# A change to a kernel

A Trainium2 kernel in Tile for eight cores. Each change is traced through the code before it is run; then its result is given, and at the end why.

## The inputs

From the reference program:

~~~python
kernel_name = 'mk_decoder_postln_d1_seqx_r8_0d24fe'
~~~

The reference program's inputs, by name, type and shape, before any split over the cores:

~~~text
x: bfloat16 [16, 100, 128]
ctx_1024: bfloat16 [16, 1444, 128]
L0_attn_Wh: bfloat16 [128, 128]
L0_attn_bh: bfloat16 [128]
L0_attn_Wq: bfloat16 [128, 128]
L0_attn_bq: bfloat16 [128]
L0_attn_Wk: bfloat16 [128, 128]
L0_attn_bk: bfloat16 [128]
L0_attn_Wv: bfloat16 [128, 128]
L0_attn_bv: bfloat16 [128]
L0_attn_beta: bfloat16 [128]
L0_attn_ln_w: bfloat16 [128]
L0_attn_ln_b: bfloat16 [128]
L0_attn_Wo: bfloat16 [128, 128]
L0_attn_bo: bfloat16 [128]
L0_xattn_qln_g: bfloat16 [128]
L0_xattn_qln_b: bfloat16 [128]
L0_xattn_kvln_g: bfloat16 [128]
L0_xattn_kvln_b: bfloat16 [128]
L0_xattn_Wq: bfloat16 [128, 128]
L0_xattn_Wk: bfloat16 [128, 128]
L0_xattn_Wv: bfloat16 [128, 128]
L0_xattn_Wg: bfloat16 [128, 128]
L0_xattn_bg: bfloat16 [128]
L0_xattn_Wo: bfloat16 [128, 128]
L0_ffn_Wr: bfloat16 [128, 8]
L0_ffn_Wg: bfloat16 [8, 128, 512]
L0_ffn_Wu: bfloat16 [8, 128, 512]
L0_ffn_Wd: bfloat16 [8, 512, 128]
~~~

## The kernel

This version passes the check below.

~~~python
import math
import numpy as np
import ml_dtypes
import concourse.tile as tile
from concourse import bass, mybir
N_CORES = 8
NB = 2
NQ = 100
C = 128
NH = 16
KEYS = 1444
NT = 11
REM = KEYS - NT * 128
NE = 8
HID = 512
EPS = 1e-5
HALF = 8 * NQ
DEPTH_SCALE = 1.0 / math.sqrt(12)
F32 = mybir.dt.float32
BF16 = mybir.dt.bfloat16
ALU = mybir.AluOpType
ACT = mybir.ActivationFunctionType
C_ID = 0
C_M144 = 128
C_HM = C_M144 + 144
C_END = C_HM + 4
def _consts():
    a = np.zeros((128, C_END), np.float32)
    a[:, C_ID:C_ID + 128] = np.eye(128)
    j = np.arange(128)
    a[:, C_M144:C_M144 + 128] = (j[:, None] % NH) == (j[None, :] % NH)
    a[:, C_M144 + 128:C_M144 + 144] = (j[:, None] % NH) == np.arange(NH)[None, :]
    for i in range(4):
        a[:, C_HM + i] = ((j % 32) // 8) == i
    return a.astype(ml_dtypes.bfloat16)
def input_shard_spec():
    ax = ("core_a", "core_b", "hbm")
    return {"x": (ax, None, None), "ctx_1024": (ax, None, None)}
def kernel(tc, ins, outs):
    nc = tc.nc
    x, ctx, out = ins["x"], ins["ctx_1024"], outs[0]
    V, S, G, T = nc.vector, nc.scalar, nc.gpsimd, nc.tensor
    consts_d = nc.inline_tensor(_consts())
    from contextlib import ExitStack
    with ExitStack() as es:
        cp = es.enter_context(tc.sbuf_pool(name="cp", bufs=1))
        wk = es.enter_context(tc.sbuf_pool(name="wk", bufs=2))
        pp = es.enter_context(tc.sbuf_pool(name="pp", bufs=4))
        ps = es.enter_context(tc.psum_pool(name="ps", bufs=2))
        def row(name):
            return ins[name][:].unsqueeze(0)
        def col(name):
            return ins[name][:].unsqueeze(1)
        xs = cp.tile([NQ, NB, C], BF16, name="xs")
        nc.sync.dma_start(out=xs[:], in_=x[:, :, :].rearrange("b n c -> n b c"))
        cst = cp.tile([128, C_END], BF16, name="cst")
        S.dma_start(out=cst[:], in_=consts_d[:])
        ident = cst[:, C_ID:C_ID + 128]
        m144 = cst[:, C_M144:C_M144 + 144]
        hmask = cst[:, C_HM:C_HM + 4]
        brow = cp.tile([1, 7, 128], BF16, name="brow")
        BK, BQ, BV, BH, BETA, BO, BG = range(7)
        for i, nm in ((BK, "attn_bk"), (BV, "attn_bv"), (BQ, "attn_bq"), (BH, "attn_bh"), (BETA, "attn_beta")):
            G.dma_start(out=brow[:, i, :], in_=row("L0_" + nm))
        wkvh = cp.tile([128, 3, 128], BF16, name="wkvh")
        wq = cp.tile([128, 128], BF16, name="wq")
        xw = cp.tile([128, 5, 128], BF16, name="xw")
        XQ, XK, XV, XG, XO = range(5)
        cx = cp.tile([128, 23, C], BF16, name="cx")
        wo = cp.tile([128, 128], BF16, name="wo")
        lnw_b = cp.tile([NQ, 128], BF16, name="lnw_b")
        lnb_b = cp.tile([NQ, 128], BF16, name="lnb_b")
        lncol = cp.tile([128, 4], BF16, name="lncol")
        def load_ctx(b, t0, n, eng):
            s0 = 12 * b + t0
            eng.dma_start(out=cx[:, s0:s0 + n, :],
                          in_=ctx[b, 128 * t0:128 * (t0 + n), :].rearrange("(p t) d -> p t d", t=n))
        V.memset(cx[:, 11, :], 0.0)
        nc.sync.dma_start(out=wkvh[:, 0, :], in_=ins["L0_attn_Wk"][:, :])
        nc.sync.dma_start(out=wq[:], in_=ins["L0_attn_Wq"][:, :])
        nc.sync.dma_start(out=wkvh[:, 1, :], in_=ins["L0_attn_Wv"][:, :])
        load_ctx(0, 0, 4, nc.sync)
        nc.sync.dma_start(out=wkvh[:, 2, :], in_=ins["L0_attn_Wh"][:, :])
        nc.sync.dma_start(out=xw[:, XK, :], in_=ins["L0_xattn_Wk"][:, :])
        nc.sync.dma_start(out=xw[:, XQ, :], in_=ins["L0_xattn_Wq"][:, :])
        nc.sync.dma_start(out=lnw_b[:], in_=ins["L0_attn_ln_w"][:].partition_broadcast(NQ))
        nc.sync.dma_start(out=lnb_b[:], in_=ins["L0_attn_ln_b"][:].partition_broadcast(NQ))
        nc.sync.dma_start(out=xw[:, XV, :], in_=ins["L0_xattn_Wv"][:, :])
        for i, nm in enumerate(["kvln_g", "kvln_b", "qln_g", "qln_b"]):
            G.dma_start(out=lncol[:, i:i + 1], in_=col("L0_xattn_" + nm))
        G.dma_start(out=brow[:, BO, :], in_=row("L0_attn_bo"))
        G.dma_start(out=brow[:, BG, :], in_=row("L0_xattn_bg"))
        nc.sync.dma_start(out=wo[:], in_=ins["L0_attn_Wo"][:, :])
        load_ctx(0, 4, 7, nc.sync)
        nc.sync.dma_start(out=xw[:, XG, :], in_=ins["L0_xattn_Wg"][:, :])
        nc.sync.dma_start(out=xw[:, XO, :], in_=ins["L0_xattn_Wo"][:, :])
        nc.sync.dma_start(out=cx[0:REM, 11, :], in_=ctx[0, 128 * NT:KEYS, :])
        nc.sync.dma_start(out=cx[64:64 + REM, 11, :], in_=ctx[1, 128 * NT:KEYS, :])
        load_ctx(1, 0, 11, nc.sync)
        wr = cp.tile([128, NE], BF16, name="wr")
        nc.sync.dma_start(out=wr[:], in_=ins["L0_ffn_Wr"][:, :])
        wg = cp.tile([128, NE, HID], BF16, name="wg")
        wu = cp.tile([128, NE, HID], BF16, name="wu")
        wd = cp.tile([128, NE, HID], BF16, name="wd")
        for h in range(2):
            e = slice(4 * h, 4 * h + 4)
            nc.sync.dma_start(out=wg[:, e, :], in_=ins["L0_ffn_Wg"][e].rearrange("e c h -> c e h"))
            nc.sync.dma_start(out=wu[:, e, :], in_=ins["L0_ffn_Wu"][e].rearrange("e c h -> c e h"))
            nc.sync.dma_start(out=wd[:, e, :].rearrange("p e (t c) -> p e t c", t=4),
                              in_=ins["L0_ffn_Wd"][e].rearrange("e (p t) c -> p e t c", t=4))
        ones = cp.tile([1, 2 * NQ], BF16, name="ones")
        V.memset(ones[:], 1.0)
        vo = cp.tile([NQ, NB, 144], BF16, name="vo")
        V.memset(vo[:, :, 128:144], 1.0)
        tw = cp.tile([1, 4], F32, name="tw")
        S.activation(tw[:, 0:1], ones[:, 0:1], ACT.Sigmoid)
        vext = cp.tile([128, 24, NH, 9], BF16, name="vext")
        V.memset(vext[:, 0:11, :, 8], 1.0)
        V.memset(vext[:, 12:23, :, 8], 1.0)
        for s_, k0 in ((11, 0), (23, 64)):
            G.memset(vext[:, s_, :, :], 0.0)
            G.memset(vext[k0:k0 + REM, s_, :, 8], 1.0)
        xhT = cp.tile([128, 23, 128], BF16, name="xhT")
        neghalf = cp.tile([128, 4], F32, name="neghalf")
        V.memset(neghalf[:], -0.5)
        epsc = cp.tile([128, 2], F32, name="epsc")
        V.memset(epsc[:, 0:1], EPS)
        V.memset(epsc[:, 1:2], EPS * EPS / (1.0 + EPS))
        Pb = [cp.tile([128, HALF + 28], BF16, name="P%d" % i) for i in range(4)]
        for i in range(4):
            G.memset(Pb[i][:, HALF:HALF + 28], 0.0)
        def psm(nm="mm", shape=(128, 512), dt=F32):
            return ps.tile(list(shape), dt, name=nm, tag="mm", bufs=3)
        def pss():
            return ps.tile([128, 2, 512], F32, name="ss", tag="ss")
        def bn(src, nm):
            st = wk.tile([NQ, 6], F32, name="st" + nm)
            mv = wk.tile([NQ, 2], F32, name="mv" + nm)
            V.bn_stats(st[:], src)
            V.bn_aggr(mv[:], st[:])
            return mv
        def rsqrt(dst, var, eps):
            p, n = var.shape[0], var.shape[1]
            ve = wk.tile([128, 4], F32, name="ve")
            G.tensor_scalar_add(ve[0:p, 0:n], var, eps)
            G.tensor_tensor(out=dst, in0=ve[0:p, 0:n], in1=neghalf[0:p, 0:n], op=ALU.pow)
        xT = cp.tile([128, NB, NQ], BF16, name="xT")
        ks = cp.tile([NQ, NB, 128], BF16, name="ks")
        qT = cp.tile([128, NB, NQ], BF16, name="qT")
        hw = cp.tile([NQ, NB, 128], F32, name="hw")
        hb = cp.tile([NQ, NB, 128], F32, name="hb")
        wkm = cp.tile([128, 4, 128], BF16, name="wkm")
        A = cp.tile([128, 4, 512], BF16, name="A")
        wT = cp.tile([128, 3, 128], BF16, name="wT")
        lnf = cp.tile([128, 4], F32, name="lnf")
        Us = [cp.tile([128, NH * NQ], BF16, name="U%d" % b) for b in range(NB)]
        x1s = [cp.tile([NQ, 128], F32, name="x1_%d" % b) for b in range(NB)]
        gates = [cp.tile([NQ, 128], F32, name="gate%d" % b) for b in range(NB)]
        x2s = [cp.tile([NQ, 128], F32, name="x2_%d" % b) for b in range(NB)]
        x2bs = [cp.tile([NQ, 128], BF16, name="x2b_%d" % b) for b in range(NB)]
        x2Ts = [cp.tile([128, NQ], BF16, name="x2T_%d" % b) for b in range(NB)]
        xcs = [cp.tile([128, NE, NQ], BF16, name="xc_%d" % b) for b in range(NB)]
        D = {}
        def phase_a(b):
            xb = xs[:, b, :]
            p2 = psm()
            T.matmul(p2[:, 0:144], lhsT=ks[:, b, :], rhs=vo[:, b, :], start=True, stop=True)
            M = wk.tile([128, 144], BF16, name="M")
            V.tensor_mul(M[:], p2[:, 0:144], m144)
            yield "kv"
            p3 = psm()
            T.matmul(p3[0:NQ, 0:144], lhsT=qT[:, b, :], rhs=M[:], start=True, stop=True)
            yield "num"
            r = wk.tile([NQ, 16], F32, name="rden")
            V.reciprocal(r[:], p3[0:NQ, 128:144])
            at = wk.tile([NQ, 128], F32, name="at")
            V.tensor_mul(at[:].rearrange("p (m h) -> p m h", h=NH),
                         p3[0:NQ, 0:128].rearrange("p (m h) -> p m h", h=NH),
                         r[:].unsqueeze(1).to_broadcast([NQ, 8, NH]))
            mv = bn(at[:], "a")
            rs = wk.tile([NQ, 1], F32, name="rsa")
            rsqrt(rs[:], mv[:, 1:2], EPS)
            yield "stat"
            V.scalar_tensor_tensor(at[:], in0=at[:], scalar=mv[:, 0:1], in1=hw[:, b, :],
                                   op0=ALU.subtract, op1=ALU.mult)
            yield "stt"
            if b:
                yield
            gt = wk.tile([NQ, 128], BF16, name="gt")
            V.scalar_tensor_tensor(gt[:], in0=at[:], scalar=rs[:], in1=hb[:, b, :], op0=ALU.mult, op1=ALU.add)
            yield "gt"
            if b:
                yield
            p4 = psm()
            T.matmul(p4[0:NQ, 0:128], lhsT=ones[:, 0:NQ], rhs=brow[:, BO, :], start=True, stop=False)
            pg = psm("gTp", (128, NQ), BF16)
            T.transpose(pg[:], gt[:], ident[0:NQ, 0:NQ])
            yield "T"
            gT = wk.tile([128, NQ], BF16, name="gT")
            V.tensor_copy(gT[:], pg[:])
            yield "gT"
            if b:
                yield
            T.matmul(p4[0:NQ, 0:128], lhsT=gT[:], rhs=wo[:], start=False, stop=True)
            yield "wo"
            y = wk.tile([NQ, 128], F32, name="ya")
            V.scalar_tensor_tensor(y[:], in0=p4[0:NQ, 0:128], scalar=0.0, in1=xb, op0=ALU.max, op1=ALU.add)
            mv = bn(y[:], "b")
            r2 = wk.tile([NQ, 2], F32, name="r2")
            rsqrt(r2[:, 0:1], mv[:, 1:2], EPS * EPS / (1.0 + EPS))
            rsqrt(r2[:, 1:2], mv[:, 1:2], EPS)
            yield "stat2"
            if b:
                yield
                yield
            z = wk.tile([NQ, 128], BF16, name="z")
            V.tensor_scalar(z[:], y[:], mv[:, 0:1], r2[:, 0:1], op0=ALU.subtract, op1=ALU.mult)
            yield "z"
            if b:
                yield
            pz = psm("zTp", (128, NQ), BF16)
            T.transpose(pz[:], z[:], ident[0:NQ, 0:NQ])
            yield "zT"
            qn = wk.tile([128, NQ], BF16, name="qn")
            V.tensor_scalar(qn[:], pz[:], lnf[:, 2:3], lnf[:, 3:4], op0=ALU.mult, op1=ALU.add)
            D["a", b] = (y, mv, r2, qn)
            yield "qn"
        def make_u(b):
            qn = D["a", b][3]
            U = Us[b]
            if b == 0:
                ups = []
                for gp in range(2):
                    u2 = pss()
                    for g2 in range(2):
                        g = 2 * gp + g2
                        for i in range(4):
                            T.matmul(u2[:, g2, NQ * i:NQ * i + NQ], lhsT=A[:, g, 128 * i:128 * i + 128], rhs=qn[:],
                                     start=True, stop=True)
                    ups.append(u2)
                for gp in range(2):
                    V.tensor_copy(U[:, 800 * gp:800 * gp + 400], ups[gp][:, 0, 0:400])
                    S.copy(out=U[:, 800 * gp + 400:800 * gp + 800], in_=ups[gp][:, 1, 0:400])
                yield
                return
            for g in range(4):
                up = psm()
                for i in range(4):
                    T.matmul(up[:, NQ * i:NQ * i + NQ], lhsT=A[:, g, 128 * i:128 * i + 128], rhs=qn[:],
                             start=True, stop=True)
                V.tensor_copy(U[:, 400 * g:400 * g + 400], up[:, 0:400])
                yield
        def phase_b(b):
            y, mv, r2, qn = D["a", b]
            V.tensor_scalar(x1s[b][:], y[:], mv[:, 0:1], r2[:, 1:2], op0=ALU.subtract, op1=ALU.mult)
            p6 = psm()
            T.matmul(p6[0:NQ, 0:128], lhsT=ones[:, 0:NQ], rhs=brow[:, BG, :], start=True, stop=False)
            T.matmul(p6[0:NQ, 0:128], lhsT=qn[:], rhs=wT[:, 1, :], start=False, stop=True)
            yield
            yield
            S.activation(gates[b][:], p6[0:NQ, 0:128], ACT.Tanh, scale=0.5)
            G.tensor_scalar(gates[b][:], gates[b][:], 1.0, 0.5, op0=ALU.add, op1=ALU.mult)
            yield
        groups = [(0, 4), (4, 4), (8, 4), (12, 4), (16, 4), (20, 3)]
        def pbn(gi, t):
            t0, n = groups[gi]
            if t == 0:
                D["p", gi] = (wk.tile([128, 4, 6], F32, name="cst6"), wk.tile([128, 4, 2], F32, name="cmv", bufs=3),
                              wk.tile([128, 4], F32, name="crs", bufs=3))
            if t < n:
                V.bn_stats(D["p", gi][0][:, t, :], cx[:, t0 + t, :])
        def paggr(gi):
            t0, n = groups[gi]
            st, mv, rs = D["p", gi]
            for t in range(n):
                V.bn_aggr(mv[:, t, :], st[:, t, :])
            rsqrt(rs[:, 0:n], mv[:, 0:n, 1], EPS)
        def pnorm(gi, half):
            t0, n = groups[gi]
            st, mv, rs = D["p", gi]
            if half == 0:
                D["xh", gi] = wk.tile([128, 4, 128], BF16, name="xh")
            xh = D["xh", gi]
            for t in range(2 * half, min(n, 2 * half + 2)):
                V.tensor_scalar(xh[:, t, :], cx[:, t0 + t, :], mv[:, t, 0:1], rs[:, t:t + 1],
                                op0=ALU.subtract, op1=ALU.mult)
        def ptrans(gi):
            t0, n = groups[gi]
            pt = psm("xhTp", (128, 4, 128), BF16)
            for t in range(n):
                T.transpose(pt[:, t, :], D["xh", gi][:, t, :], ident)
            V.tensor_scalar(xhT[:, t0:t0 + n, :], pt[:, 0:n, :], lnf[:, 0:1], lnf[:, 1:2],
                            op0=ALU.mult, op1=ALU.add)
            if gi == 2:
                V.memset(xhT[:, 11, REM:64], 0.0)
                V.memset(xhT[:, 11, 64 + REM:128], 0.0)
        def vproj(gi):
            t0, n = groups[gi]
            pv = psm()
            for t in range(n):
                T.matmul(pv[:, 128 * t:128 * t + 128], lhsT=xhT[:, t0 + t, :], rhs=wT[:, 0, :], start=True, stop=True)
            m = 3 if gi == 2 else n
            V.tensor_copy(vext[:, t0:t0 + m, :, 0:8],
                          pv[:, 0:128 * m].rearrange("p (t h e) -> p t h e", h=NH, e=8))
            if gi == 2:
                for s_, k0 in ((11, 0), (23, 64)):
                    V.tensor_copy(vext[k0:k0 + REM, s_, :, 0:8],
                                  pv[k0:k0 + REM, 384:512].rearrange("p (h e) -> p h e", e=8))
        SC = 1.0 / math.sqrt(8.0)
        def score(k, slot, half, parts):
            P = Pb[k % 4]
            sp = pss()
            for g2 in range(2):
                c0 = HALF * half + 400 * g2
                for (b, k0, kn) in parts:
                    T.matmul(sp[k0:k0 + kn, g2, 0:400], lhsT=xhT[:, slot, k0:k0 + kn],
                             rhs=Us[b][:, c0:c0 + 400], start=True, stop=True, tile_position=(0, k0))
            S.activation(P[:, 0:HALF].rearrange("p (g c) -> p g c", g=2), sp[:, :, 0:400], ACT.Exp, scale=SC)
        def apply(k, slot, half, parts):
            P = Pb[k % 4]
            for (b, k0, kn) in parts:
                vs = 23 if k0 else slot
                for h in range(8):
                    hh = 8 * half + h
                    T.matmul(acc[:, b, 9 * hh:9 * hh + 9], lhsT=P[:, NQ * h:NQ * h + 128],
                             rhs=vext[:, vs, hh, :], start=(k == 0 and h == 0),
                             stop=(slot == (11 if b == 0 else 22)), skip_group_check=True)
        def layernorm(y, dsts):
            mv = bn(y, "c")
            rs = wk.tile([NQ, 1], F32, name="rsc")
            rsqrt(rs[:], mv[:, 1:2], EPS)
            yield 2
            for d in dsts:
                V.tensor_scalar(d, y, mv[:, 0:1], rs[:], op0=ALU.subtract, op1=ALU.mult)
        def post_attn(b):
            t9 = acc[0:NQ, b, :].rearrange("q (h e) -> q h e", e=9)
            r = wk.tile([NQ, NH], F32, name="rx")
            V.reciprocal(r[:], t9[:, :, 8])
            yg = wk.tile([NQ, NH, 8], F32, name="yg")
            V.tensor_mul(yg[:], t9[:, :, 0:8], r[:].unsqueeze(2).to_broadcast([NQ, NH, 8]))
            yb = wk.tile([NQ, 128], BF16, name="yb")
            V.tensor_mul(yb[:], yg[:].rearrange("q h e -> q (h e)"), gates[b][:])
            yield 1
            py = psm("yTp", (128, NQ), BF16)
            T.transpose(py[:], yb[:], ident[0:NQ, 0:NQ])
            yield 0
            yT = wk.tile([128, NQ], BF16, name="yT")
            V.tensor_copy(yT[:], py[:])
            yield 1
            po = psm()
            T.matmul(po[0:NQ, 0:128], lhsT=yT[:], rhs=wT[:, 2, :], start=True, stop=True)
            yield 0
            y = wk.tile([NQ, 128], F32, name="yx")
            V.tensor_add(y[:], po[0:NQ, 0:128], x1s[b][:])
            yield from layernorm(y[:], [x2bs[b][:], x2s[b][:]])
            yield 1
        def route(b):
            px = psm("x2Tp", (128, NQ), BF16)
            T.transpose(px[:], x2bs[b][:], ident[0:NQ, 0:NQ])
            yield 0
            V.tensor_copy(x2Ts[b][:], px[:])
            yield 1
            pr = psm()
            T.matmul(pr[0:NQ, 0:NE], lhsT=x2Ts[b][:], rhs=wr[:], start=True, stop=True)
            yield 0
            mx = wk.tile([NQ, 8], F32, name="mx")
            V.max(mx[:], pr[0:NQ, 0:NE])
            nm = wk.tile([NQ, 1], F32, name="nmx")
            V.tensor_scalar(nm[:], mx[:, 0:1], mx[:, 1:2], -0.5, op0=ALU.add, op1=ALU.mult)
            mk = wk.tile([NQ, NE], F32, name="mk")
            V.tensor_scalar(mk[:], pr[0:NQ, 0:NE], mx[:, 1:2], 0.5 * DEPTH_SCALE, op0=ALU.is_ge, op1=ALU.mult)
            yield 1
            th = wk.tile([NQ, NE], F32, name="th")
            S.activation(th[:], pr[0:NQ, 0:NE], ACT.Tanh, bias=nm[:])
            yield 1
            cw = wk.tile([NQ, NE], BF16, name="cw")
            V.scalar_tensor_tensor(cw[:], in0=th[:], scalar=1.0, in1=mk[:], op0=ALU.add, op1=ALU.mult)
            dg = wk.tile([NQ, NE, NQ], BF16, name="dg")
            for k in range(2):
                V.tensor_mul(dg[:, 4 * k:4 * k + 4, :], ident[0:NQ, 0:NQ].unsqueeze(1).to_broadcast([NQ, 4, NQ]),
                             cw[:, 4 * k:4 * k + 4].unsqueeze(2).to_broadcast([NQ, 4, NQ]))
                yield 1
                pc = psm()
                T.matmul(pc[:, 0:400], lhsT=x2bs[b][:], rhs=dg[:, 4 * k:4 * k + 4, :].rearrange("q e n -> q (e n)"),
                         start=True, stop=True)
                yield 0
                dst = xcs[b][:, 4 * k:4 * k + 4, :].rearrange("c e n -> c (e n)")
                if b == 1:
                    S.copy(out=dst, in_=pc[:, 0:400])
                else:
                    V.tensor_copy(dst, pc[:, 0:400])
                yield 1
        def lagged(g):
            for lag in g:
                for _ in range((lag or 0) + 1):
                    yield
        mine = [cp.tile([NQ, C], BF16, name="mine%d" % b) for b in range(NB)]
        def ffn(b):
            xT2, xc = x2Ts[b], xcs[b]
            po = psm("facc")
            hs = {}
            def gu(e):
                pgu = pss()
                for t in range(4):
                    T.matmul(pgu[:, 0, NQ * t:NQ * t + NQ], lhsT=wg[:, e, t::4], rhs=xT2[:], start=True, stop=True)
                for t in range(4):
                    T.matmul(pgu[:, 1, NQ * t:NQ * t + NQ], lhsT=wu[:, e, t::4], rhs=xc[:, e, :], start=True, stop=True)
                sg = wk.tile([128, 400], BF16, name="sg")
                S.activation(sg[:], pgu[:, 0, 0:400], ACT.Silu)
                hh = wk.tile([128, 400], BF16, name="hh")
                V.tensor_mul(hh[:], sg[:], pgu[:, 1, 0:400])
                hs[e] = hh
            def down(e):
                for t in range(4):
                    T.matmul(po[0:NQ, 0:128], lhsT=hs[e][:, NQ * t:NQ * t + NQ], rhs=wd[:, e, 128 * t:128 * t + 128],
                             start=(e == 0 and t == 0), stop=(e == NE - 1 and t == 3))
            for e in range(NE):
                gu(e)
                yield
                if e:
                    down(e - 1)
            yield
            down(NE - 1)
            y = wk.tile([NQ, 128], F32, name="yf")
            V.tensor_add(y[:], po[0:NQ, 0:128], x2s[b][:])
            yield from layernorm(y[:], [mine[b][:]])
            yield
        def weights_a():
            G.tensor_mul(wkm[:], xw[:, XK, :].unsqueeze(1).to_broadcast([128, 4, 128]),
                         hmask.unsqueeze(2).to_broadcast([128, 4, 128]))
            G.tensor_copy(lnf[:], lncol[:])
            G.tensor_scalar_mul(lnf[:, 2:3], lnf[:, 2:3], (1.0 + EPS) ** -0.5)
        def weights_b():
            pas = []
            for gp in range(2):
                pa = pss()
                for g2 in range(2):
                    g = 2 * gp + g2
                    T.matmul(pa[:, g2, :], lhsT=xw[32 * g:32 * g + 32, XQ, :],
                             rhs=wkm[32 * g:32 * g + 32, :, :].rearrange("p i d -> p (i d)"),
                             start=True, stop=True, tile_position=(32 * g, 0))
                pas.append(pa)
            for gp in range(2):
                S.copy(out=A[:, 2 * gp:2 * gp + 2, :], in_=pas[gp][:])
        def weights_c():
            pt = psm("wTp", (128, 3, 128), BF16)
            for k, i in enumerate((XV, XG, XO)):
                T.transpose(pt[:, k, :], xw[:, i, :], ident)
            S.copy(out=wT[:], in_=pt[:])
        def pull(g, n=1):
            for _ in range(n):
                if next(g, "end") == "end":
                    return
        def chain(*gs):
            for g in gs:
                yield from g
        man = es.enter_context(tc.manual_schedule())
        ptx = psm("xTp", (128, NB, NQ), BF16)
        for b in range(NB):
            T.transpose(ptx[:, b, :], xs[:, b, :], ident[0:NQ, 0:NQ])
        V.tensor_copy(xT[:], ptx[:])
        pkv = [pss() for b in range(NB)]
        def proj(b, i, wi, rows):
            o = pkv[b][0:NQ, 0 if i < 2 else 1, 128 * (i % 2):128 * (i % 2) + 128]
            T.matmul(o, lhsT=xT[:, b, :], rhs=wkvh[:, wi, :], start=True, stop=False)
            for j, rr in enumerate(rows):
                T.matmul(o, lhsT=ones[:, 0:NQ], rhs=brow[:, rr, :], start=False, stop=(j == len(rows) - 1))
            return o
        ko = proj(0, 0, 0, [BK])
        S.activation(ks[:, 0, :], ko, ACT.Sigmoid)
        vp = psm("vp")
        T.matmul(vp[0:NQ, 0:128], lhsT=xT[:, 0, :], rhs=wkvh[:, 1, :], start=True, stop=False)
        T.matmul(vp[0:NQ, 0:128], lhsT=ones[:, 0:NQ], rhs=brow[:, BV, :], start=False, stop=True)
        V.tensor_copy(vo[:, 0, 0:128], vp[0:NQ, 0:128])
        pq = psm("pq")
        T.matmul(pq[:, 0:200], lhsT=wq[:], rhs=xT[:].rearrange("c b q -> c (b q)"), start=True, stop=False)
        T.matmul(pq[:, 0:200], lhsT=brow[:, BQ, :], rhs=ones[:], start=False, stop=True)
        S.activation(qT[:].rearrange("c b q -> c (b q)"), pq[:, 0:200], ACT.Sigmoid)
        a0 = phase_a(0)
        pull(a0)
        k1 = proj(1, 0, 0, [BK])
        S.activation(ks[:, 1, :], k1, ACT.Sigmoid)
        weights_a()
        S.activation(tw[:, 1:2], epsc[0:1, 0:1], ACT.Tanh)
        pbn(0, 0)
        pull(a0)
        h0 = proj(0, 3, 2, [BH, BETA])
        pull(a0)
        v1 = proj(1, 2, 1, [BV])
        S.copy(out=vo[:, 1, 0:128], in_=v1)
        V.tensor_mul(hw[:, 0, :], h0, lnw_b[:])
        pull(a0)
        V.tensor_mul(hb[:, 0, :], h0, lnb_b[:])
        h1 = proj(1, 3, 2, [BH, BETA])
        weights_c()
        pbn(0, 1)
        pull(a0)
        pull(a0)
        pbn(0, 2)
        pbn(0, 3)
        pull(a0)
        pull(a0)
        weights_b()
        paggr(0)
        pull(a0)
        V.tensor_mul(hw[:, 1, :], h1, lnw_b[:])
        V.tensor_mul(hb[:, 1, :], h1, lnb_b[:])
        pbn(1, 0)
        pbn(1, 1)
        pull(a0)
        pull(a0)
        pnorm(0, 0)
        pull(a0)
        pnorm(0, 1)
        for _ in make_u(0):
            pass
        ptrans(0)
        a1 = phase_a(1)
        pull(a1)
        pbn(1, 2)
        pbn(1, 3)
        paggr(1)
        acc = ps.tile([128, 2, 144], F32, name="acc", tag="acc", bufs=1)
        steps = []
        for t in range(NT):
            for half in range(2):
                steps.append((t, half, [(0, 0, 128)]))
        for half in range(2):
            steps.append((11, half, [(0, 0, 64), (1, 64, 64)]))
        for t in range(NT):
            for half in range(2):
                steps.append((12 + t, half, [(1, 0, 128)]))
        streamB = chain(a1, make_u(1))
        b0, b1 = phase_b(0), phase_b(1)
        streamC = lagged(chain(post_attn(0), route(0)))
        for k, st in enumerate(steps):
            score(k, *st)
            if k >= 2:
                apply(k - 2, *steps[k - 2])
            if k == 0:
                vproj(0)
            pull(streamB)
            if 3 <= k < 6:
                pull(b0)
            if 25 <= k < 28:
                pull(b1)
            for g in range(1, 6):
                j = k - 8 * g
                if g > 1 and -14 <= j < -10:
                    pbn(g, j + 14)
                if g > 1 and j == -10:
                    paggr(g)
                if j in (-7, -6):
                    pnorm(g, j + 7)
                if j == -4:
                    ptrans(g)
                if j == -1:
                    vproj(g)
            if k >= 26:
                pull(streamC)
        for k in (44, 45):
            apply(k, *steps[k])
        pull(streamB, 100)
        pull(streamC, 100)
        S.activation(tw[:, 3:4], epsc[0:1, 0:1], ACT.Silu)
        f0 = ffn(0)
        c1 = chain(post_attn(1), route(1))
        pull(c1)
        for _ in range(14):
            pull(f0)
            pull(c1)
        pull(c1, 100)
        pull(f0, 100)
        f1 = ffn(1)
        pull(f1, 100)
        every = [cp.tile([NQ, N_CORES, C], BF16, name="every%d" % b) for b in range(NB)]
        for b in range(NB):
            with tc.collective(replica_groups=[list(range(8))], shared_outs=[every[b][:]], sems=1) as cc:
                (recv,) = cc.sems
                cc.remote_dma_broadcast_einops(every[b][:], mine[b][:], remote_sem=recv, repeat="R p f -> S p R f")
                cc.wait_inc(recv, 16, acquire=[every[b][:]])
            nc.sync.dma_start(out=out[b::2, :, :].rearrange("r n c -> n r c"), in_=every[b][:])
~~~

## The check

Each version is built for the chip and then run in the instruction-level simulator with its race detector on. The run must end, and the outputs must be finite and agree with the reference within bounds. A version can fail by a data race, a semaphore race, a deadlock, NaN or inf, wrong values, a read of memory that it has not written, or a refusal by the build. The simulator fills memory that was never written with NaN and refuses most reads of bytes that still belong to an earlier tile. Tile gives a tile its slot at its first write; tiles of one tag take their slots in the order in which the code first writes them, while other ready work may be reordered; a deadlock over slots is found when the kernel is built. The race detector takes semaphore waits and drains, with what follows from them, as order. Queue order serves between TensorE's matmuls and transposes, except in the row-tile case below; on another engine it does not order a compute instruction's write after an earlier compute instruction's read, whatever the distance. It also counts as data races, when nothing orders them, two engines on one PSUM bank and 32-partition quadrant, reads included; two matmuls from different row tiles of one tiling mode into one bank and quadrant; and two Pool instructions in which different Q7 cores both read or both write the same 16 partitions, the cores being counted from each operand's start partition. A wait on an engine's compute instruction covers its earlier compute instructions. Most reads of SBUF or PSUM bytes last written under another tensor's name are refused, padding included.

## Change 1, to the kernel above

~~~diff
--- before.py
+++ after.py
@@ -149,11 +149,12 @@
         qT = cp.tile([128, NB, NQ], BF16, name="qT")
         hw = cp.tile([NQ, NB, 128], F32, name="hw")
         hb = cp.tile([NQ, NB, 128], F32, name="hb")
+        hmf = cp.tile([128, 4], F32, name="hmf")
         wkm = cp.tile([128, 4, 128], BF16, name="wkm")
         A = cp.tile([128, 4, 512], BF16, name="A")
         wT = cp.tile([128, 3, 128], BF16, name="wT")
         lnf = cp.tile([128, 4], F32, name="lnf")
-        Us = [cp.tile([128, NH * NQ], BF16, name="U%d" % b) for b in range(NB)]
+        Us = [[cp.tile([128, 400], BF16, name="U%d%d" % (b, g)) for g in range(4)] for b in range(NB)]
         x1s = [cp.tile([NQ, 128], F32, name="x1_%d" % b) for b in range(NB)]
         gates = [cp.tile([NQ, 128], F32, name="gate%d" % b) for b in range(NB)]
         x2s = [cp.tile([NQ, 128], F32, name="x2_%d" % b) for b in range(NB)]
@@ -227,28 +228,17 @@
             yield "qn"
         def make_u(b):
             qn = D["a", b][3]
-            U = Us[b]
-            if b == 0:
-                ups = []
-                for gp in range(2):
-                    u2 = pss()
-                    for g2 in range(2):
-                        g = 2 * gp + g2
-                        for i in range(4):
-                            T.matmul(u2[:, g2, NQ * i:NQ * i + NQ], lhsT=A[:, g, 128 * i:128 * i + 128], rhs=qn[:],
-                                     start=True, stop=True)
-                    ups.append(u2)
-                for gp in range(2):
-                    V.tensor_copy(U[:, 800 * gp:800 * gp + 400], ups[gp][:, 0, 0:400])
-                    S.copy(out=U[:, 800 * gp + 400:800 * gp + 800], in_=ups[gp][:, 1, 0:400])
-                yield
-                return
+            ups = []
             for g in range(4):
-                up = psm()
+                up = psm()[:] if g < 2 or b else u2[:, g % 2, :]
                 for i in range(4):
                     T.matmul(up[:, NQ * i:NQ * i + NQ], lhsT=A[:, g, 128 * i:128 * i + 128], rhs=qn[:],
                              start=True, stop=True)
-                V.tensor_copy(U[:, 400 * g:400 * g + 400], up[:, 0:400])
+                if b == 0 and g % 2 == 0:
+                    u2 = pss()
+                    S.copy(out=Us[b][g][:], in_=up[:, 0:400])
+                else:
+                    V.tensor_copy(Us[b][g][:], up[:, 0:400])
                 yield
         def phase_b(b):
             y, mv, r2, qn = D["a", b]
@@ -261,7 +251,7 @@
             S.activation(gates[b][:], p6[0:NQ, 0:128], ACT.Tanh, scale=0.5)
             G.tensor_scalar(gates[b][:], gates[b][:], 1.0, 0.5, op0=ALU.add, op1=ALU.mult)
             yield
-        groups = [(0, 4), (4, 4), (8, 4), (12, 4), (16, 4), (20, 3)]
+        groups = {0: (0, 2), 6: (2, 2), 1: (4, 4), 2: (8, 4), 3: (12, 4), 4: (16, 4), 5: (20, 3)}
         def pbn(gi, t):
             t0, n = groups[gi]
             if t == 0:
@@ -289,16 +279,20 @@
             pt = psm("xhTp", (128, 4, 128), BF16)
             for t in range(n):
                 T.transpose(pt[:, t, :], D["xh", gi][:, t, :], ident)
-            V.tensor_scalar(xhT[:, t0:t0 + n, :], pt[:, 0:n, :], lnf[:, 0:1], lnf[:, 1:2],
-                            op0=ALU.mult, op1=ALU.add)
-            if gi == 2:
-                V.memset(xhT[:, 11, REM:64], 0.0)
-                V.memset(xhT[:, 11, 64 + REM:128], 0.0)
+                if t == n - 1:
+                    V.tensor_scalar(xhT[:, t0:t0 + n, :], pt[:, 0:n, :], lnf[:, 0:1], lnf[:, 1:2],
+                                    op0=ALU.mult, op1=ALU.add)
+                    if gi == 2:
+                        V.memset(xhT[:, 11, REM:64], 0.0)
+                        V.memset(xhT[:, 11, 64 + REM:128], 0.0)
+                yield
         def vproj(gi):
             t0, n = groups[gi]
             pv = psm()
             for t in range(n):
                 T.matmul(pv[:, 128 * t:128 * t + 128], lhsT=xhT[:, t0 + t, :], rhs=wT[:, 0, :], start=True, stop=True)
+                if t < n - 1:
+                    yield
             m = 3 if gi == 2 else n
             V.tensor_copy(vext[:, t0:t0 + m, :, 0:8],
                           pv[:, 0:128 * m].rearrange("p (t h e) -> p t h e", h=NH, e=8))
@@ -306,15 +300,15 @@
                 for s_, k0 in ((11, 0), (23, 64)):
                     V.tensor_copy(vext[k0:k0 + REM, s_, :, 0:8],
                                   pv[k0:k0 + REM, 384:512].rearrange("p (h e) -> p h e", e=8))
+            yield
         SC = 1.0 / math.sqrt(8.0)
         def score(k, slot, half, parts):
             P = Pb[k % 4]
             sp = pss()
             for g2 in range(2):
-                c0 = HALF * half + 400 * g2
                 for (b, k0, kn) in parts:
                     T.matmul(sp[k0:k0 + kn, g2, 0:400], lhsT=xhT[:, slot, k0:k0 + kn],
-                             rhs=Us[b][:, c0:c0 + 400], start=True, stop=True, tile_position=(0, k0))
+                             rhs=Us[b][2 * half + g2][:], start=True, stop=True, tile_position=(0, k0))
             S.activation(P[:, 0:HALF].rearrange("p (g c) -> p g c", g=2), sp[:, :, 0:400], ACT.Exp, scale=SC)
         def apply(k, slot, half, parts):
             P = Pb[k % 4]
@@ -426,12 +420,9 @@
             yield from layernorm(y[:], [mine[b][:]])
             yield
         def weights_a():
-            G.tensor_mul(wkm[:], xw[:, XK, :].unsqueeze(1).to_broadcast([128, 4, 128]),
-                         hmask.unsqueeze(2).to_broadcast([128, 4, 128]))
-            G.tensor_copy(lnf[:], lncol[:])
-            G.tensor_scalar_mul(lnf[:, 2:3], lnf[:, 2:3], (1.0 + EPS) ** -0.5)
+            for i in range(4):
+                S.mul(wkm[:, i, :], xw[:, XK, :], hmf[:, i:i + 1])
         def weights_b():
-            pas = []
             for gp in range(2):
                 pa = pss()
                 for g2 in range(2):
@@ -439,14 +430,12 @@
                     T.matmul(pa[:, g2, :], lhsT=xw[32 * g:32 * g + 32, XQ, :],
                              rhs=wkm[32 * g:32 * g + 32, :, :].rearrange("p i d -> p (i d)"),
                              start=True, stop=True, tile_position=(32 * g, 0))
-                pas.append(pa)
-            for gp in range(2):
-                S.copy(out=A[:, 2 * gp:2 * gp + 2, :], in_=pas[gp][:])
-        def weights_c():
+                S.copy(out=A[:, 2 * gp:2 * gp + 2, :], in_=pa[:])
+        def weights_c(ks_):
             pt = psm("wTp", (128, 3, 128), BF16)
-            for k, i in enumerate((XV, XG, XO)):
-                T.transpose(pt[:, k, :], xw[:, i, :], ident)
-            S.copy(out=wT[:], in_=pt[:])
+            for k in ks_:
+                T.transpose(pt[:, k, :], xw[:, (XV, XG, XO)[k], :], ident)
+            S.copy(out=wT[:, ks_[0]:ks_[-1] + 1, :], in_=pt[:, ks_[0]:ks_[-1] + 1, :])
         def pull(g, n=1):
             for _ in range(n):
                 if next(g, "end") == "end":
@@ -455,6 +444,7 @@
             for g in gs:
                 yield from g
         man = es.enter_context(tc.manual_schedule())
+        V.tensor_copy(hmf[:], hmask)
         ptx = psm("xTp", (128, NB, NQ), BF16)
         for b in range(NB):
             T.transpose(ptx[:, b, :], xs[:, b, :], ident[0:NQ, 0:NQ])
@@ -480,46 +470,49 @@
         pull(a0)
         k1 = proj(1, 0, 0, [BK])
         S.activation(ks[:, 1, :], k1, ACT.Sigmoid)
+        S.activation(tw[:, 1:2], epsc[0:1, 0:1], ACT.Exp)
         weights_a()
-        S.activation(tw[:, 1:2], epsc[0:1, 0:1], ACT.Tanh)
         pbn(0, 0)
+        pbn(0, 1)
         pull(a0)
         h0 = proj(0, 3, 2, [BH, BETA])
         pull(a0)
+        V.tensor_mul(hw[:, 0, :], h0, lnw_b[:])
+        pull(a0)
+        V.tensor_mul(hb[:, 0, :], h0, lnb_b[:])
+        paggr(0)
         v1 = proj(1, 2, 1, [BV])
         S.copy(out=vo[:, 1, 0:128], in_=v1)
-        V.tensor_mul(hw[:, 0, :], h0, lnw_b[:])
-        pull(a0)
-        V.tensor_mul(hb[:, 0, :], h0, lnb_b[:])
         h1 = proj(1, 3, 2, [BH, BETA])
-        weights_c()
-        pbn(0, 1)
-        pull(a0)
-        pull(a0)
-        pbn(0, 2)
-        pbn(0, 3)
-        pull(a0)
-        pull(a0)
+        pull(a0)
+        pull(a0)
+        pbn(6, 0)
+        pull(a0)
+        pull(a0)
+        pbn(6, 1)
+        weights_c([0])
         weights_b()
-        paggr(0)
-        pull(a0)
+        pull(a0)
+        G.tensor_copy(lnf[:], lncol[:])
+        G.tensor_scalar_mul(lnf[:, 2:3], lnf[:, 2:3], (1.0 + EPS) ** -0.5)
         V.tensor_mul(hw[:, 1, :], h1, lnw_b[:])
         V.tensor_mul(hb[:, 1, :], h1, lnb_b[:])
-        pbn(1, 0)
-        pbn(1, 1)
-        pull(a0)
-        pull(a0)
         pnorm(0, 0)
         pull(a0)
-        pnorm(0, 1)
+        pull(a0)
+        paggr(6)
+        pull(a0)
+        for _ in ptrans(0):
+            pass
         for _ in make_u(0):
             pass
-        ptrans(0)
         a1 = phase_a(1)
         pull(a1)
-        pbn(1, 2)
-        pbn(1, 3)
+        pnorm(6, 0)
+        for _ in range(4):
+            pbn(1, _)
         paggr(1)
+        pull(a1)
         acc = ps.tile([128, 2, 144], F32, name="acc", tag="acc", bufs=1)
         steps = []
         for t in range(NT):
@@ -530,38 +523,42 @@
         for t in range(NT):
             for half in range(2):
                 steps.append((12 + t, half, [(1, 0, 128)]))
-        streamB = chain(a1, make_u(1))
-        b0, b1 = phase_b(0), phase_b(1)
-        streamC = lagged(chain(post_attn(0), route(0)))
+        fill = {}
+        def at(k, g, n=100):
+            for i in range(k, k + n):
+                fill.setdefault(i, []).append(g)
+        def call(f, *args):
+            f(*args)
+            yield
+        at(0, ptrans(6), 2)
+        at(0, vproj(0), 2)
+        at(2, vproj(6), 2)
+        at(0, chain(a1, make_u(1)))
+        at(5, call(weights_c, [1, 2]))
+        at(9, phase_b(0))
+        at(24, phase_b(1))
+        for g in range(1, 6):
+            j = 8 * g
+            if g > 1:
+                for t in range(4):
+                    at(j - 16 + t, call(pbn, g, t), 1)
+                at(j - 12, call(paggr, g), 1)
+            at(j - 9 if g > 1 else 0, call(pnorm, g, 0), 1)
+            at(j - 8 if g > 1 else 1, call(pnorm, g, 1), 1)
+            at(j - 6, ptrans(g), 4)
+            at(j - 2, vproj(g), 4)
+        at(26, lagged(chain(post_attn(0), route(0))))
         for k, st in enumerate(steps):
             score(k, *st)
             if k >= 2:
                 apply(k - 2, *steps[k - 2])
-            if k == 0:
-                vproj(0)
-            pull(streamB)
-            if 3 <= k < 6:
-                pull(b0)
-            if 25 <= k < 28:
-                pull(b1)
-            for g in range(1, 6):
-                j = k - 8 * g
-                if g > 1 and -14 <= j < -10:
-                    pbn(g, j + 14)
-                if g > 1 and j == -10:
-                    paggr(g)
-                if j in (-7, -6):
-                    pnorm(g, j + 7)
-                if j == -4:
-                    ptrans(g)
-                if j == -1:
-                    vproj(g)
-            if k >= 26:
-                pull(streamC)
+            for g in fill.get(k, []):
+                pull(g)
         for k in (44, 45):
             apply(k, *steps[k])
-        pull(streamB, 100)
-        pull(streamC, 100)
+        for k in range(46, 90):
+            for g in fill.get(k, []):
+                pull(g)
         S.activation(tw[:, 3:4], epsc[0:1, 0:1], ACT.Silu)
         f0 = ffn(0)
         c1 = chain(post_attn(1), route(1))
~~~

### Trace

1. Hunks in the diff's order.
- New F32 tile `hmf`. `Us` becomes eight [128, 400] tiles.
- `make_u`: for b=0, groups 0 and 1 use tag "mm" and groups 2 and 3 use tag "ss". Copies alternate between S and V.
- `groups` becomes a dict. Old group 0 splits into 0 (slots 0,1) and 6 (slots 2,3).
- `ptrans` and `vproj` become generators, and each keeps its "mm" tile across several pulls.
- `score` indexes `Us[b][2 * half + g2]`.
- `weights_a` moves to S with `hmf` as scale. `weights_b` copies each `pa` at once. `weights_c` takes a list.
- The prologue is reordered and the `lnf` writes move later.
- The step loop is driven by `fill`, with new start trips.

2. `hmf` and `weights_a`. `V.tensor_copy(hmf[:], hmask)` writes all four columns before `S.mul(wkm[:, i, :], xw[:, XK, :], hmf[:, i:i + 1])`. The scale is a [128,1] fp32 SBUF operand, a form the Trainium skill gives for ScalarE's affine. The product equals the old masked product. No fault here.

3. `make_u(0)`: is `u2` ever unbound or overwritten? At g=0 `up` is an mm tile and `u2 = pss()` follows. At g=2 `up = u2[:, 0, :]`, and a fresh `u2` is made after the matmuls. At g=3 `up` is `u2[:, 1, :]` of that fresh tile. Each `up` is copied under its own tile, and the S and V reads fall in different banks. With half=1, g2=1, `Us[b][3]` holds old columns 1200 to 1599. Indices agree.

4. Prologue order. Pulls of `a0` give kv, num, then stat after `h0`; `hw[:, 0, :]` is written before stt, `hb[:, 0, :]` before gt. `lnf` is written before qn and `ptrans(0)`. In `weights_b` the second `pa` needs a free "ss" slot: that of the first `pa` after its copy on S, or that of `pkv[1]`, released by V's `hw`/`hb` products for b=1. Ahead of those on V stands only stat2, whose `p4` was finished on PE before `weights_b`. That wait can be met.

5. SBUF rings for the split groups. "xh" has two slots in the order 0, 6, 1, 2, 3. `pnorm(1, 0)` at k=0 takes group 0's slot after `ptrans(0)`. `pnorm(2, 0)` at k=7 takes group 6's after its transposes at k=0,1. "cst6" reuses group 0's slot for group 1 after `paggr(0)`. These are sound.

6. Data before use. `vproj(0)` ends at k=1 and `apply(0)` comes at k=2. `vproj(6)` ends at k=3, before `apply(4)` at k=6. Group 1 transposes at k=2..5 and projects at k=6..9; `score` needs slot 4 at k=8 and `apply(8)` is at k=10. Group 5 transposes at k=34..37 and projects at 38..40; `apply(40)` is at k=42. All are timely.

7. `phase_a(1)` timing. Its yields number kv 1, num 2, stat 3, stt 4, extra 5, gt 6, extra 7, T 8, gT 9, extra 10, wo 11. Two pulls come before the loop, so trip k makes pull k+3. T therefore runs at k=5, gT at k=6, wo at k=8, qn at k=15, and `make_u(1)` at k=16..19. `Us[1]` is needed at k=22, so the values arrive in time.

8. PSUM "mm" has `bufs=3`. Are more than three tiles open at once now that generators hold them?
- k=0: `p3` is unread until stat; `ptrans(6)` opens one and `vproj(0)` another, which makes three. Stat then frees `p3`. It fits.
- k=2: `vproj(6)` opens one (to k=3) and `ptrans(1)` opens `pt` (to k=5). It fits.
- k=5: the fill order is the order of the `at` calls: the `a1` chain, then `weights_c`, then `ptrans(1)`.

9. Trip k=5 in detail. The chain writes `p4` with its bias matmul (`start=True, stop=False`) and `pg` with `T.transpose(pg[:], gt[:], ...)`, then yields "T". Open now are:
- group 1's `pt`, whose transpose t=3 and V read are emitted later in this same trip;
- `p4`, whose closing matmul comes at k=8;
- `pg`, whose reader `V.tensor_copy(gT[:], pg[:])` comes at k=6.

Next `call(weights_c, [1, 2])` makes `pt = psm("wTp", ...)` and transposes into it at once. That is a fourth tile.

10. Can any of the three be released first? On PE, in written order, the `weights_c` transposes stand before `ptrans(1)`'s t=3 and before the wo matmul. So `pt` and `p4` cannot be finished by PE while it waits there. `pg` is released by V's gT copy. On V that copy follows `ptrans(1)`'s `V.tensor_scalar(xhT[:, 4:8, :], ...)` from k=5, which needs PE's t=3. The cycle is: PE waits for a slot, V waits for t=3, and t=3 stands behind the waiting PE instruction.

11. Could the t=3 transpose overtake? Ordinary Tile scheduling may reorder other ready work, and t=3 is ready, since `pnorm(1, 1)` ran at k=1. But this code stands under `tc.manual_schedule()`, whose body is not printed; the name points to written order per engine. If it holds, the cycle is certain. If reordering applied, t=3 could go first and free a slot.

12. Did the earlier version meet this? There `ptrans(1)` opened and closed within k=4, and `weights_c` ran in the prologue. At its T trip (k=6) only `p4` and `pg` were open. The four-tile state is new.

13. Later trips, briefly. At k=9 `p6` joins group 1's `pv`, with `p4` read by stat2 earlier in the trip. At k=14 `pz` joins `pv` of group 2. At k=16..19 each `up` closes in its trip. At k=26 `p6` of b=1, `ptrans(4)`'s `pt` and `py` make at most three. `wT` slots 1 and 2 are written at k=5, before `phase_b(0)` at k=9. Only k=5 overflows.

14. Weighing. Values, indices and SBUF rings hold up. The one fault met is the fourth "mm" tile at k=5, with a cycle through PE and V under written order; slot deadlocks are found when the kernel is built. The remaining doubt is how strictly the manual schedule keeps order. The forecast is a deadlock at build.

Verdict before the run: it deadlocks (chance of passing: 20 in 100).

### Result

The version deadlocked.

~~~text
concourse.bass_interp.DeadlockException: Deadlock detected!
Tile wTp_505 (needed by I-506, InstMatmult from kernel.py::437) is waiting for a slot of tag 'mm' of pool 'ps' (bufs=3); all of that tag's slots are held by gTp_503, mm_501, xhTp_448.
If the tiles on a line above must be live at the same time, raise bufs= for their tag or give some of them another tag.
Core 0, ins I-507, InstMatmult from kernel.py::437 deadlocked waiting for instruction I-506, InstMatmult from kernel.py::437 to start in instruction I-507
Core 0, ins I-508, InstTensorCopy from kernel.py::438 deadlocked waiting for instruction I-507, InstMatmult from kernel.py::437 to complete in instruction I-508
Core 0, ins I-508, InstTensorCopy from kernel.py::438 deadlocked waiting for instruction I-506, InstMatmult from kernel.py::437 to complete in instruction I-508
Core 0, ins I-509, InstMatmult from kernel.py::281 deadlocked waiting for instruction I-507, InstMatmult from kernel.py::437 to start in instruction I-509
Core 0, ins I-510, InstTensorScalarPtr from kernel.py::283 deadlocked waiting for instruction I-509, InstMatmult from kernel.py::281 to complete in instruction I-510
Core 0, ins I-512, InstMatmult from kernel.py::310 deadlocked waiting for instruction I-509, InstMatmult from kernel.py::281 to start in instruction I-512
Core 0, ins I-513, InstMatmult from kernel.py::310 deadlocked waiting for instruction I-512, InstMatmult from kernel.py::310 to start in instruction I-513
Core 0, ins I-514, InstActivation from kernel.py::312 deadlocked waiting for instruction I-512, InstMatmult from kernel.py::310 to complete in instruction I-514
Core 0, ins I-514, InstActivation from kernel.py::312 deadlocked waiting for instruction I-513, InstMatmult from kernel.py::310 to complete in instruction I-514
Core 0, ins I-514, InstActivation from kernel.py::312 deadlocked waiting for instruction I-508, InstTensorCopy from /opt
~~~

## Trying a fix

Steps 9 and 10 found this fault. `wTp_505` is the `weights_c` tile; `xhTp_448`, `mm_501` and `gTp_503` are group 1's `pt`, then `p4` and `pg`. I-509 at line 281 is the t=3 transpose, queued behind I-507. The call needs a trip with a spare slot.

~~~diff
--- before.py
+++ after.py
@@ -535,5 +535,5 @@
         at(2, vproj(6), 2)
         at(0, chain(a1, make_u(1)))
-        at(5, call(weights_c, [1, 2]))
+        at(4, call(weights_c, [1, 2]))
         at(9, phase_b(0))
         at(24, phase_b(1))
~~~

At k=4 the chain makes only an empty yield and `vproj(6)` closed at k=3, so only group 1's `pt` is open and `wTp` is the second tile. Its copy on S needs only its own transposes. At k=5 `pt`, `p4` and `pg` then fill exactly three slots. `wT` stays ready for k=9. Recounting later trips finds at most three tiles; a race hidden by the deadlock is the remaining risk. Chance of passing: 86 in 100.

The patched version passed the check.

The run confirms that the order of trips now builds and passes the whole check, races included; the patched version was not run on a chip. The patch cures the fault for the check: at k=4 `wTp` is the second "mm" tile, so every request finds a slot. It keeps all of the change, moving only one transpose-and-copy call a trip earlier. The later counts needed no mending.

## Why change 1 failed

The rule that decides the case is that, when all slots of a tag are taken, the release of at least one holder must not wait behind the new request. It comes from `bufs=3` in the code and from the waits "to start" in the message, which show written order kept on PE. Before the change `ptrans` opened and closed its tile in one call, and `weights_c` ran in the prologue.

On a chip. The build stops while the instructions are being ordered, so no program exists and nothing reaches a chip.

The trace in hindsight. Steps 9 and 10 decided it.

The pass bears out step 13's "Only k=5 overflows" as far as the build goes, and a recount agrees. At k=10 `ptrans(2)` opens `pt` beside `p6`, which makes two. At k=14 `pz` and `pv` of group 2 make two, `pt` having closed at k=13. At k=26 the gate activation reads `p6` before `ptrans(4)` opens its tile, and `py` opens only at k=28, so two is the most there; step 13's bound of three is loose but holds.

Step 6 has one slip: group 5 has three slots, so its transposes run at k=34..36, not 34..37. This changes nothing in its conclusion.

Step 11 rested on the unprinted body of `tc.manual_schedule()`; the message's waits "to start" settle that written order holds on PE. The message names `gTp_503` as a holder but is cut off before the gT copy appears, so that this copy waits on V behind the `xhT` write (I-510) is read from the written order of the code.

To carry over. When a helper that opens and closes a PSUM tile is split across trips under a manual schedule, count the open tiles of its tag at each trip in emission order, and, where all slots are taken, check that some holder's release does not wait behind the new request.
